# A change to a kernel

A Trainium2 kernel in raw Bass. Each change is traced through the code before it is run; then its result is given, and at the end why.

## The inputs

The reference program's inputs, by name, type and shape:

~~~text
x: float32 [4, 512, 512]
ctx_512: float32 [4, 512, 128]
L0_attn_Wq: float32 [512, 1024]
L0_attn_Wk: float32 [512, 1024]
L0_attn_Wv: float32 [512, 2048]
L0_attn_Wg: float32 [512, 2048]
L0_attn_Ws: float32 [512, 1024]
L0_attn_Wo: float32 [2048, 512]
L0_attn_g_norm_weight: float32 [128]
L0_ffn_gate_w: float32 [1408, 512]
L0_ffn_up_w: float32 [1408, 512]
L0_ffn_down_w: float32 [512, 1408]
L0_ffn_gate_s: float32 [1408]
L0_ffn_up_s: float32 [1408]
L0_ffn_down_s: float32 [512]
~~~

## The kernel

This version passes the check below. Parts that the changes do not touch are left out, as marked.

~~~python
import concourse.bass as bass
from concourse import mybir
from contextlib import ExitStack
F32 = mybir.dt.float32
F32R = mybir.dt.float32r
ALU = mybir.AluOpType
ACT = mybir.ActivationFunctionType
AX = mybir.AxisListType
P = 128
B = 4
T = 512
D = 512
KT = D // P
# ... lines 14 to 17 left out
DK = 64
DV = 128
# ... lines 20 to 25 left out
CHUNK_AT = [0, 512, 1024]
# ... lines 27 to 33 left out
X_SCALE = DH ** -0.5
# ... lines 35 to 38 left out
INTER = 1408
IC = INTER // P
def wait(eng, sem, value):
    if isinstance(value, int) and value <= 0:
        return
    eng.wait_ge(sem, value)
def mm3(pe, out, w, x, start, stop):
    (w_hi, w_lo), (x_hi, x_lo) = w, x
    pe.matmul(out, w_lo, x_hi, start=start, stop=False)
    pe.matmul(out, w_hi, x_lo, start=False, stop=False)
    return pe.matmul(out, w_hi, x_hi, start=False, stop=stop)
class Norm:
    def __init__(self, ctx, nc, name, acc, slots):
# ... lines 52 to 58 left out
        self.stats_ready = ctx.enter_context(nc.semaphore(name + "_stats_ready"))
# ... lines 60 to 68 left out
    def statistics(self, b, slot, tiles=range(TT)):
        for t in tiles:
            done = self.nc.vector.bn_stats(self.stats[:, slot, t, :], self.rows(b, t))
            if t == TT - 1:
                done.then_inc(self.stats_ready, 1)
    def aggregate(self, slot):
        for t in range(TT):
            last = self.nc.vector.bn_aggr(self.mv[:, slot, t, :], self.stats[:, slot, t, :])
        last.then_inc(self.mv_ready, 1)
    def inverse_deviation(self, pool, slot, turn):
        nc = self.nc
        pool.wait_ge(self.mv_ready, turn + 1)
        nc.gpsimd.tensor_tensor(self.rstd[:, slot, :], self.mv[:, slot, :, 1], self.eps[:, :], ALU.add)\
            .then_inc(self.var_ready, 1)
        pool.wait_ge(self.var_ready, turn + 1)
        nc.gpsimd.tensor_tensor(self.rstd[:, slot, :], self.rstd[:, slot, :], self.minus_half[:, :], ALU.pow)\
            .then_inc(self.rstd_ready, 1)
    def apply(self, dve, b, slot, turn, tiles=range(TT)):
        if 0 in tiles:
            dve.wait_ge(self.rstd_ready, turn + 1)
        for t in tiles:
            a = self.rows(b, t)
            self.nc.vector.tensor_scalar(a, a, self.mv[:, slot, t, 0:1], self.rstd[:, slot, t:t + 1],
                                         ALU.subtract, ALU.mult).then_inc(self.done, 1)
def phase_attention(nc, x, Wq, Wk, Wv, Wg, Ws, Wo, gw, acc, ident, norm):
    with ExitStack() as ctx:
        def sb(name, shape, dt=F32):
            return ctx.enter_context(nc.sbuf_tensor("a_" + name, shape, dt))
        def sem(name):
            return ctx.enter_context(nc.semaphore("a_" + name))
# ... lines 99 to 140 left out
        ps = ctx.enter_context(nc.psum_tensor("a_ps", [P, 8, 512], F32))
# ... lines 142 to 146 left out
        HALF = [slice(0, DK), slice(DK, P)]
# ... lines 148 to 157 left out
        xlo_ready = sem("xlo_ready")
# ... lines 159 to 201 left out
        added = sem("added")
# ... lines 203 to 253 left out
        def _(pool):
# ... lines 255 to 286 left out
            def mask_diagonals(n):
# ... lines 288 to 291 left out
                both = causal[:, 0, CHUNK_AT[1]:CHUNK_AT[1] + 2 * P]
# ... lines 293 to 341 left out
        def _(pe):
# ... lines 343 to 352 left out
            def project(m, i, b, pair):
# ... lines 354 to 366 left out
                for k in range(KT):
                    if i in (S, Q, K):
                        w = (S, Q, K).index(i)
                        mm = mm3(pe, bank, (qks_hi[:, k, w, :], qks_lo[:, k, w, :]),
                                 (xT_hi[:, k, b * T:(b + 1) * T], xT_lo[:, k, b * T:(b + 1) * T]), k == 0, k == KT - 1)
                    else:
                        t = b * T + (i - VG) * P
                        mm = mm3(pe, bank, (xT_hi[:, k, t:t + P], xT_lo[:, k, t:t + P]),
                                 (vg_hi[:, k, :], vg_lo[:, k, :]), k == 0, k == KT - 1)
                mm.then_inc(proj_done, 1)
            def blocks(banks, i, col, first, last):
# ... lines 378 to 384 left out
                for h in range(2):
                    mm = pe.matmul(banks[h][:, out], left_hi[HALF[h], i * P:(i + 1) * P], right_hi[HALF[h], first:last],
                                   start=False, stop=True)
                return mm
            def chunks(n):
                wait(pe, diag_masked, n)
                for c in range(2):
                    for i, col, first in CHUNKS[c]:
                        mm = blocks((okb, tb) if c == 1 else ch, i, col, first, T)
                    mm.then_inc(chunk_done, 1)
            def last_chunk(n):
                pe.wait_ge(chunk_act, 2 * n + 1)
                pe.wait_ge(chunk_dve, 4 * n + 1)
                for i, col, first in CHUNKS[2]:
                    mm = blocks(ch, i, col, first, T)
                mm.then_inc(chunk_done, 1)
            def diagonals(n):
                for i in range(TT):
                    mm = blocks(ch, i, i * P, i * P, (i + 1) * P)
                mm.then_inc(diag_done, 1)
            def states(n, j):
                pe.wait_ge(v_ready, 4 * n + 4)
                for i in range(TT - 1):
                    for h in range(2):
                        mm = pe.matmul(tb[HALF[h], i * P:(i + 1) * P], e[:, i, DK * h:DK * (h + 1)],
# ... lines 410 to 415 left out
            def project_out(n, pair):
                pe.wait_ge(wo_ready, pair + 1)
                wait(pe, oTlo_ready, 2 * n)
                for t in range(TT):
                    if t >= 2:
                        wait(pe, added, 4 * (n - 1) + t - 1)
                    for h in range(2):
                        mm = mm3(pe, ob[t % 2], (oT_hi[:, h, t * P:(t + 1) * P], oT_lo[:, h, t * P:(t + 1) * P]),
                                 (wo_hi[:, h, :], wo_lo[:, h, :]), h == 0, h == 1)
                    mm.then_inc(wo_done, 1)
            def slots(n):
                pe.wait_ge(masked, 2 * n + 2)
                pe.wait_ge(chunk_dve, 4 * n + 4)
                for i in range(TT):
                    for h in range(2):
                        mm = pe.matmul(okb[DK * h:DK * (h + 1), i * P:T], e[:, i, DK * h:DK * (h + 1)],
# ... lines 432 to 434 left out
            def values(n, j):
# ... lines 436 to 443 left out
                for t in range(1, TT):
                    for h in range(2):
                        mm = pe.matmul(ob[h][:, t * P:(t + 1) * P], wT[HALF[h], t * P:(t + 1) * P],
# ... lines 447 to 452 left out
            def step(n, p, j, first, last):
                b1, pair1 = (j + 1) % B, p if j < B - 1 else p + 1
# ... lines 455 to 490 left out
            for half in range(2):
                pe.wait_ge(first_x_in[half], 16)
                for k in range(KT):
                    for t in (2 * half, 2 * half + 1):
                        mm = pe.transpose(x_bank(0, k)[:, t * P:(t + 1) * P], acc[:, t, k * P:(k + 1) * P], ident[:, :])
# ... lines 496 to 508 left out
        def _(act):
            def high_x(b):
                for k in range(KT):
                    act.wait_ge(xt_done, b * KT + k + 1)
                    nc.scalar.copy(xT_hi[:, k, b * T:(b + 1) * T], x_bank(b, k)).then_inc(xhi_ready, 1)
            def high_left(src):
                nc.scalar.copy(left_hi[:, :], src).then_inc(left_hi_ready, 1)
            def high_right(src):
                nc.scalar.copy(right_hi[:, :], src).then_inc(right_hi_ready, 1)
            def copy_proj(m, i, b):
# ... lines 519 to 527 left out
                else:
                    nc.scalar.copy(v[:, b % 2, i - VG, :], bank[:, 0:2 * DV]).then_inc(v_ready, 1)
                    wait(act, og_ready, 2 * (m - 1))
                    nc.scalar.activation(gate[:, b % 2, i - VG, :], bank[:, 2 * DV:4 * DV], ACT.Tanh,
                                         scale=0.5).then_inc(tanh_ready, 1)
            def copy_chunks(n):
                act.wait_ge(chunk_done, 3 * n + 1)
                nc.scalar.copy(causal[:, 0, 0:T], ch[0]).then_inc(chunk_act, 1)
                act.wait_ge(chunk_done, 3 * n + 2)
                nc.scalar.copy(causal[:, 0, CHUNK_AT[1]:CHUNK_AT[1] + T], okb).then_inc(chunk_act, 1)
            def copy_oT(n):
                for h in range(2):
                    wait(act, oT_done, 2 * (n - 1) + h + 1)
                    nc.scalar.activation(oT_hi[:, h, :], ob[h], ACT.Copy,
                                         scale=gw_half[:, 0:1]).then_inc(oThi_ready, 1)
            def copy_e(m):
                act.wait_ge(e_done, m + 1)
                nc.scalar.copy(e[:, :, :].rearrange("p i c -> p (i c)"), tb).then_inc(e_ready, 1)
            def step(n, p, j, first, last):
                b1 = (j + 1) % B
# ... lines 548 to 559 left out
                nc.scalar.activation(pv, pv, ACT.Exp, scale=QK_SCALE).then_inc(pv_ready, 1)
# ... lines 561 to 570 left out
                for half in range(2):
                    if half:
                        act.wait_ge(og_ready, 2 * n + 1)
                    for t in range(TT):
                        g = 2 * t + half
                        sq = nc.scalar.activation(squares[:, g, 0:DV], ob[half][:, t * P:(t + 1) * P], ACT.Square,
                                                  scale=DV ** -0.5, accum_out=ss[:, g:g + 1])
# ... lines 578 to 588 left out
        def _(dve):
            def low_x(b):
                for k in range(KT):
                    dve.wait_ge(xhi_ready, b * KT + k + 1)
                    nc.vector.tensor_tensor(xT_lo[:, k, b * T:(b + 1) * T], x_bank(b, k),
                                            xT_hi[:, k, b * T:(b + 1) * T].bitcast(F32), ALU.subtract)\
                        .then_inc(xlo_ready, 1)
# ... lines 596 to 606 left out
            def gating(m, i, b):
                dve.wait_ge(tanh_ready, 4 * m + i)
                nc.vector.scalar_tensor_tensor(out=gate[:, b % 2, i - VG, :], in0=gate[:, b % 2, i - VG, :],
                                               scalar=1.0, in1=pj[(b + i) % 2][:, 2 * DV:4 * DV], op0=ALU.add,
                                               op1=ALU.mult).then_inc(gate_ready, 1)
# ... lines 612 to 619 left out
            def mask_chunks(n):
                for c, h, bank in ((0, 1, ch[1]), (1, 1, tb), (2, 0, ch[0]), (2, 1, ch[1])):
                    dve.wait_ge(chunk_done, 3 * n + c + 1)
                    blocks = CHUNK_LEN[c] // P
                    nc.vector.tensor_tensor(causal[:, h, CHUNK_AT[c]:CHUNK_AT[c] + CHUNK_LEN[c]],
                                            bank[:, 0:CHUNK_LEN[c]],
                                            mask[:, CHUNK_MASK[c]:CHUNK_MASK[c] + blocks, :].rearrange("p a t -> p (a t)"),
                                            ALU.mult).then_inc(chunk_dve, 1)
# ... lines 628 to 641 left out
            def low_oT(n):
                for h in range(2):
                    wait(dve, oThi_ready, 2 * (n - 1) + h + 1)
                    nc.vector.scalar_tensor_tensor(out=oT_lo[:, h, :], in0=ob[h],
                                                   scalar=gw_half[:, 0:1], in1=oT_hi[:, h, :].bitcast(F32),
                                                   op0=ALU.mult, op1=ALU.subtract).then_inc(oTlo_ready, 1)
            def add_out(n, b, tiles):
                for t in tiles:
                    wait(dve, wo_done, 4 * (n - 1) + t + 1)
                    a = acc[:, TT * b + t, :]
                    nc.vector.tensor_tensor(a, a, ob[t % 2], ALU.add).then_inc(added, 1)
            def statistics(n, b):
                dve.wait_ge(added, 4 * n)
                norm.statistics(b, b)
                dve.wait_ge(norm.stats_ready, b + 1)
                norm.aggregate(b)
            def step(n, p, j, first, last):
                b1 = (j + 1) % B
# ... lines 660 to 671 left out
                nc.vector.tensor_tensor(okn, okb, rz[:, :], ALU.mult).then_inc(okn_ready, 1)
# ... lines 673 to 680 left out
                nc.vector.tensor_tensor(pv, scores,
                                        mx[:, :].rearrange("p (g o) -> p g o", o=1).broadcast_to([P, 2 * TT, DK]),
                                        ALU.subtract).then_inc(sub_ready, 1)
# ... lines 684 to 688 left out
                nc.vector.tensor_reduce(rowsum[:, :], pv, AX.X, ALU.add).then_inc(sum_ready, 1)
# ... lines 690 to 692 left out
                nc.vector.tensor_tensor(wT, okb, rz[:, :], ALU.mult).then_inc(wT_ready, 1)
# ... lines 694 to 710 left out
                for half in (1, 0):
# ... lines 712 to 715 left out
                    nc.vector.tensor_tensor(og[:, :, :].rearrange("p (t h) c -> p t h c", h=2)[:, :, half, :],
                                            ob[half].rearrange("p (t c) -> p t c", c=DV),
                                            gate[:, j % 2, :, half * DV:(half + 1) * DV], ALU.mult).then_inc(og_ready, 1)
# ... lines 719 to 734 left out
def phase_cross(nc, ctx_in, acc, ident, norm):
    with ExitStack() as ctx:
        def sb(name, shape, dt=F32):
            return ctx.enter_context(nc.sbuf_tensor("x_" + name, shape, dt))
        def sem(name):
            return ctx.enter_context(nc.semaphore("x_" + name))
# ... lines 741 to 755 left out
        ps = ctx.enter_context(nc.psum_tensor("x_ps", [P, 8, 512], F32))
# ... lines 757 to 759 left out
        trb = ps[:, 7, :]
        HALF = [slice(0, ROWS), slice(ROWS, P)]
# ... lines 762 to 787 left out
        added = sem("added")
# ... lines 789 to 809 left out
        def _(sp):
# ... lines 811 to 834 left out
            def body(b, first, last):
                for q in range(4):
                    if not (last and q > 1):
                        place_keys(b * 4 + q + 2, (q + 2) % 4)
                    if not (last and q == 3):
                        put_max_rows(b * 4 + q + 1, (q + 1) % 4)
                    if not last:
                        get_rows(b * 4 + q + 4, b + 1, q)
                if first:
                    sp.wait_ge(norm.done, TT * B)
            each_batch(sp, body)
        @block.gpsimd
        def _(pool):
# ... lines 848 to 856 left out
            def plus_zero(out, in_):
                return nc.gpsimd.tensor_tensor(out, in_, zero[:, :, :, :].broadcast_to(in_.shape), ALU.add)
            def rounded(out, in_):
                return plus_zero(out.bitcast(F32R), in_)
            def operands(u, b, q):
                wait(pool, opsT_done, TILES * (u - 1))
                pool.wait_ge(keys_in[q % 2], 16 * (2 * b + q // 2 + 1))
                if isinstance(u, int) and u < 3:
# ... lines 865 to 870 left out
                split_rows = not (isinstance(u, int) and u == 0)
# ... lines 872 to 879 left out
                if split_rows:
                    nc.gpsimd.tensor_tensor(x[:, :, :, 2 * DH:3 * DH].bitcast(F32R), rows, x[:, :, :, 0:DH],
                                            ALU.subtract)
                nc.gpsimd.tensor_tensor(k[:, :, :, DH:2 * DH].bitcast(F32R), keys, k[:, :, :, 0:DH], ALU.subtract)\
# ... lines 884 to 886 left out
            def split_max(u, q):
# ... lines 888 to 892 left out
                nc.gpsimd.tensor_tensor(m[:, :, :, 1, :].bitcast(F32R), nm[:, q % 2], m[:, :, :, 0, :], ALU.subtract)\
# ... lines 894 to 902 left out
            def body(b, first, last):
                for q in range(4):
                    u = b * 4 + q
                    if not (last and q == 3):
                        split_max(u + 1, (q + 1) % 4)
                    if not (last and q >= 1):
                        operands(u + 3, b if q == 0 else b + 1, (q + 3) % 4)
                    if q == 0 and not first:
                        norm.inverse_deviation(pool, 0, B + b - 1)
                    if q == 1 and first:
                        norm.inverse_deviation(pool, B - 1, B - 1)
            each_batch(pool, body)
        @block.tensor
        def _(pe):
            def transpose_operands(u, q, i):
                if i == 0:
                    pe.wait_ge(ops_ready, u + 1)
                for t in range(TT):
                    src = kn[:, q % 2, t, :, :] if i == 0 else xq[:, q % 2, t, 2 * (i - 1):2 * i, :]
                    src = src.rearrange("p h r -> p (h r)")
                    mm = pe.transpose(operand_bank(u, i)[:, t * P:(t + 1) * P], src, ident[:, :])
                mm.then_inc(opsT_done, 1)
            def max_scores(u, q, i, par):
# ... lines 926 to 931 left out
                if isinstance(u, int) and u == 0:
                    wait(pe, max_read, turn - 5)
                elif q > 0 or turn > 2:
                    pe.wait_ge(max_read, 32 * u + turn - 2)
                elif turn < 2:
# ... lines 937 to 939 left out
            def transpose_max(u, q):
                pe.wait_ge(mhl_ready, u + 1)
                for t in range(TT):
                    mm = pe.transpose(trb[0:16, t * P:(t + 1) * P],
                                      mhl[:, q % 2, t].rearrange("p a b c -> p (a b c)"), ident[:, :])
                mm.then_inc(mT_done, 1)
# ... lines 946 to 956 left out
            def weighted(u, q, s):
# ... lines 958 to 963 left out
                for i in range(4):
                    mm = pe.matmul(avb[32 * i:32 * (i + 1), :], cv[:, q, t, g, :], prob[:, (s + i // 2) % 4, i % 2, :],
                                   start=(t == 0), stop=(t == TT - 1))
                mm.then_inc(av_done, 1)
            def transpose_weighted(u, g):
                pe.wait_ge(avs_ready, 2 * u + g + 1)
                for t in range(TT):
                    mm = pe.transpose(trb[:, t * P:(t + 1) * P], avs[:, g, t * P:(t + 1) * P], ident[:, :])
                mm.then_inc(avT_done, 1)
# ... lines 973 to 1025 left out
            def body(b, first, last):
                for q in range(4):
                    u = b * 4 + q
                    for s in range(16):
                        turns = [(u + ahead, (q + ahead) % 4, i, par) for ahead, i in max_turns(first, q, s)
                                 if not (last and q + ahead > 3) for par in range(2)]
                        for turn in turns[:1]:
                            max_scores(*turn)
                        scores(u, q, s)
                        for turn in turns[1:]:
                            max_scores(*turn)
                        one_transpose(u, q, s, first, last)
                        if s % 2 and s > 1:
                            weighted(u, q, s - 3)
                        elif s == 1 and not (first and q == 0):
                            weighted(u - 1, (q - 1) % 4, 14)
            each_batch(pe, body)
# ... lines 1043 to 1046 left out
        def _(act):
            def copy_keys(u, q):
                act.wait_ge(opsT_done, TILES * u + 1)
                if isinstance(u, int) and u == 0:
                    for g in range(2):
                        nc.scalar.copy(ks[HALF[1 - g], q, 1, :], operand_bank(u, 0)[HALF[g], :])
                nc.scalar.copy(ks[:, q, 0, :], operand_bank(u, 0)).then_inc(opsT_ready, 1)
            def copy_queries(u, q, i):
                act.wait_ge(opsT_done, TILES * u + i + 1)
                nc.scalar.copy(qs[:, q, i - 1, :], operand_bank(u, i)).then_inc(opsT_ready, 1)
            def copy_max(u, q):
                act.wait_ge(mT_done, u + 1)
                wait(act, mrow_in, 64 * (u - 1))
                nc.scalar.copy(mT[:, q % 2, :], trb[0:16, :]).then_inc(mT_ready, 1)
            def copy_weighted(u, g):
                act.wait_ge(av_done, 8 * u + 4 * g + 4)
                wait(act, avT_done, 2 * u + g - 1)
                nc.scalar.copy(avs[:, g, :], avb).then_inc(avs_ready, 1)
# ... lines 1065 to 1069 left out
            def body(b, first, last):
                for q in range(4):
                    u = b * 4 + q
                    more = not (last and q > 1)
                    for s in range(16):
                        if s == 2 and not (first and q == 0):
                            copy_weighted(u - 1, 1)
                        if s == 10:
                            copy_weighted(u, 0)
                        if s % 2 == 0:
                            wait(act, av_done, 8 * u + s // 2 - 1)
                        for par in (1, 0):
                            act.wait_ge(score_done[par], 16 * u + s + 1)
                            nc.scalar.activation(prob[:, s % 4, par, :], score_bank(q, s, par), ACT.Exp,
                                                 scale=X_SCALE).then_inc(exp_done[par], 1)
                        if s == 0 and not (first and q == 0) and not (last and q == 3):
                            copy_queries(u + 1, (q + 1) % 4, 4)
                        if s == 4 and more:
                            copy_keys(u + 2, (q + 2) % 4)
                        if s in (6, 8) and more:
                            copy_queries(u + 2, (q + 2) % 4, s // 2 - 2)
                        if s == 10 and not (last and q == 3):
                            copy_max(u + 1, (q + 1) % 4)
                        if s == 14 and more:
                            copy_queries(u + 2, (q + 2) % 4, 3)
            each_batch(act, body)
            copy_weighted(UNITS - 1, 1)
        @block.vector
        def _(dve):
# ... lines 1099 to 1105 left out
            def normalise(u, g):
                dve.wait_ge(avT_done, 2 * u + g + 1)
                rows = trb.rearrange("p (t h c) -> p t h c", t=TT, h=4)
                nc.vector.reciprocal(rec[:, g, :, :], rows[:, :, :, DH]).then_inc(rec_ready, 1)
                dve.wait_ge(rec_ready, 2 * u + g + 1)
                nc.vector.tensor_tensor(avn[:, g], rows[:, :, :, 0:DH],
                                        rec[:, g].rearrange("p t (h o) -> p t h o", o=1).broadcast_to([P, TT, 4, DH]),
                                        ALU.mult).then_inc(avn_ready, 1)
            def add(u, b, q, g):
                dve.wait_ge(avn_ready, 2 * u + g + 1)
                a = acc[:, bass.ds(b * TT, TT), P * q + 64 * g:P * q + 64 * (g + 1)]
                nc.vector.tensor_tensor(a, a, avn[:, g].rearrange("p t h c -> p t (h c)"), ALU.add).then_inc(added, 1)
# ... lines 1118 to 1121 left out
            nc.vector.tensor_tensor(xq[:, 0, :, :, 2 * DH:3 * DH].bitcast(F32R), rows, xq[:, 0, :, :, 0:DH],
                                    ALU.subtract).then_inc(first_ready, 1)
# ... lines 1124 to 1127 left out
            def body(b, first, last):
                for q in range(4):
                    u = b * 4 + q
                    for s in range(16):
                        stats_unit, use_unit = q == int(first), q == int(first) + 1
                        norm_of = (B - 1, B - 1, B - 1) if first else (b - 1, 0, B + b - 1)
                        if stats_unit and s == 6 and not first:
                            dve.wait_ge(added, 2 * u)
                        if stats_unit and s == 14:
                            dve.wait_ge(norm.stats_ready, norm_of[2] + 1)
                        for ahead, i in max_turns(first, q, s):
                            if not (last and q + ahead > 3):
                                reduce_max(u + ahead, (q + ahead) % 4, i)
                        if s == 3 and not (first and q == 0):
                            normalise(u - 1, 1)
                        if s == 4 and not (first and q == 0):
                            add(u - 1, b if q else b - 1, (q - 1) % 4, 1)
                        if stats_unit and s in (6, 8, 10, 12):
                            norm.statistics(*norm_of[:2], tiles=[s // 2 - 3])
                        if stats_unit and s == 14:
                            norm.aggregate(norm_of[1])
                        if use_unit and s in (6, 8, 10, 12):
                            norm.apply(dve, *norm_of, tiles=[s // 2 - 3])
                        if s == 13:
                            normalise(u, 0)
                        if s == 14:
                            add(u, b, q, 0)
            each_batch(dve, body)
            normalise(UNITS - 1, 1)
            add(UNITS - 1, B - 1, 3, 1)
def phase_ffn(nc, gate_w, up_w, down_w, gate_s, up_s, down_s, out, acc, ident, norm):
    with ExitStack() as ctx:
        def sb(name, shape, dt=F32):
            return ctx.enter_context(nc.sbuf_tensor("f_" + name, shape, dt))
        def sem(name):
            return ctx.enter_context(nc.semaphore("f_" + name))
        xT_hi = sb("xT_hi", [P, KT, B * T], F32R)
        xT_lo = sb("xT_lo", [P, KT, B * T], F32R)
# ... lines 1166 to 1181 stand in the diff
        ps = ctx.enter_context(nc.psum_tensor("f_ps", [P, 8, 512], F32))
# ... lines 1183 to 1192 stand in the diff
        scales_ready = sem("scales_ready")
        raw_gu_in = sem("raw_gu_in")
        raw_down_in = sem("raw_down_in")
        down_scaled = sem("down_scaled")
        scale_now = sem("scale_now")
        xt_done = sem("xt_done")
        xhi_ready = sem("xhi_ready")
        xlo_ready = sem("xlo_ready")
        guT_done = sem("guT_done")
        downT_done = sem("downT_done")
        gu_hi_ready = sem("gu_hi_ready")
        gu_lo_ready = sem("gu_lo_ready")
        down_hi_ready = sem("down_hi_ready")
        down_lo_ready = sem("down_lo_ready")
        gu_done = sem("gu_done")
        tanh_ready = sem("tanh_ready")
        silu_ready = sem("silu_ready")
        h_ready = sem("h_ready")
        h_hi_ready = sem("h_hi_ready")
        h_lo_ready = sem("h_lo_ready")
        down_done = sem("down_done")
# ... lines 1214 to 1224 stand in the diff
                sp.dma_start(raw_down[:, :, :],
                             down_w[:, bass.ts(c, P)].rearrange("(k p) i -> p k i", p=P)).then_inc(raw_down_in, 16)
                for w, m in enumerate((gate_w, up_w)):
                    sp.dma_start(raw_gu[:, w, :], m[bass.ts(c, P), :]).then_inc(raw_gu_in, 16)
            sp.dma_start(ds[:, :], down_s.rearrange("(c p) -> p c", p=P),
                         allow_slow_non_contiguous=True).then_inc(ds_in, 16)
            load(0)
            for scale, m in ((gs_half, gate_s), (us, up_s)):
                sp.dma_start(scale[:, :], m.rearrange("(c p) -> p c", p=P),
                             allow_slow_non_contiguous=True).then_inc(scales_in, 16)
            with sp.Fori(1, IC) as c:
# ... lines 1236 to 1238 left out
            for b in range(B):
                for half in range(2):
                    sp.wait_ge(norm.done, TT * (2 * B + b) + 2 * half + 2)
                    tiles = slice(TT * b + 2 * half, TT * b + 2 * half + 2)
                    sp.dma_start(out[b, 2 * P * half:2 * P * (half + 1)].rearrange("(t p) d -> p t d", p=P),
                                 acc[:, tiles, :]).then_inc(stored, 16)
            sp.wait_ge(stored, 2 * 16 * B)
        @block.gpsimd
        def _(pool):
            nc.gpsimd.memset(half[:, :], 0.5).then_inc(half_ready, 1)
            def scale_down(c):
                pool.wait_ge(raw_down_in, 16 * (c + 1))
                wait(pool, downT_done, c)
                nc.gpsimd.tensor_tensor(down[:, :, :], raw_down[:, :, :],
                                        ds[:, :].rearrange("p (k o) -> p k o", o=1).broadcast_to([P, KT, P]),
# ... lines 1254 to 1260 stand in the diff
            pool.wait_ge(half_ready, 1)
            pool.wait_ge(scales_in, 32)
            nc.gpsimd.tensor_tensor(gs_half[:, :], gs_half[:, :], half[:, :], ALU.mult).then_inc(scales_ready, 1)
# ... lines 1264 to 1277 stand in the diff
                pe.wait_ge(raw_gu_in, 32 * (c + 1))
# ... lines 1279 to 1285 stand in the diff
                    for k in range(KT):
                        mm = pe.transpose(trb[w][:, k * P:(k + 1) * P], raw_gu[:, w, k * P:(k + 1) * P], ident[:, :])
                    mm.then_inc(guT_done, 1)
            def transpose_down(c):
                pe.wait_ge(down_scaled, c + 1)
                pe.wait_ge(gu_lo_ready, 2 * c + 1)
                for k in range(KT):
                    mm = pe.transpose(trb[0][:, k * P:(k + 1) * P], down[:, k, :], ident[:, :])
                mm.then_inc(downT_done, 1)
            def gate_up(v, c, b, x_batch=None):
                if x_batch is not None:
                    transpose_x(x_batch, (0, 1))
                pe.wait_ge(gu_lo_ready, 2 * c + 2)
                wait(pe, h_ready, v - 1)
                for w in range(2):
# ... lines 1301 to 1320 stand in the diff
            def transpose_x(b, tiles):
                if b == B - 1 and 0 in tiles:
                    pe.wait_ge(norm.done, TT * 2 * B)
                    pe.wait_ge(added, TT)
                for k in tiles:
                    u = b * KT + k
                    if u == KT:
                        pe.wait_ge(down_lo_ready, 1)
                    if b:
                        wait(pe, xlo_ready, u - 1)
                    for t in range(TT):
                        mm = pe.transpose(x_bank(b, k)[:, t * P:(t + 1) * P], acc[:, TT * b + t, k * P:(k + 1) * P],
                                          ident[:, :])
                    mm.then_inc(xt_done, 1)
            transpose_x(0, range(KT))
            transpose_gu(0)
# ... lines 1337 to 1375 stand in the diff
                    nc.scalar.copy(xT_hi[:, k, b * T:(b + 1) * T], x_bank(b, k)).then_inc(xhi_ready, 1)
            high_x(0)
            high_gu(0)
            high_down(0)
# ... lines 1380 to 1428 stand in the diff
                if last:
                    dve.wait_ge(added, 4 * v + TT)
                    norm.statistics(b, b, [TT - 1])
            def low_x(b):
                for k in range(KT):
                    dve.wait_ge(xhi_ready, b * KT + k + 1)
                    nc.vector.tensor_tensor(xT_lo[:, k, b * T:(b + 1) * T], x_bank(b, k),
                                            xT_hi[:, k, b * T:(b + 1) * T].bitcast(F32), ALU.subtract)\
                        .then_inc(xlo_ready, 1)
            low_x(0)
            low_gu(0)
            low_down(0)
            dve.wait_ge(scales_ready, 2)
            take_scales(0)
            low_x(1)
            norm.statistics(B - 1, 0)
# ... lines 1445 to 1469 stand in the diff
        ident = ctx.enter_context(nc.sbuf_tensor("ident", [P, P], F32))
        norm = Norm(ctx, nc, "norm", acc, B)
        phase_attention(nc, x, Wq, Wk, Wv, Wg, Ws, Wo, gw, acc, ident, norm)
        phase_cross(nc, ctx_in, acc, ident, norm)
        phase_ffn(nc, gate_w, up_w, down_w, gate_s, up_s, down_s, out, acc, ident, norm)
_INS = ['x', 'ctx_512', 'L0_attn_Wq', 'L0_attn_Wk', 'L0_attn_Wv', 'L0_attn_Wg', 'L0_attn_Ws', 'L0_attn_Wo',
        'L0_attn_g_norm_weight', 'L0_ffn_gate_w', 'L0_ffn_up_w', 'L0_ffn_down_w', 'L0_ffn_gate_s', 'L0_ffn_up_s',
        'L0_ffn_down_s']
_OUTS = [((4, 512, 512), 'float32')]
def kernel(**inputs):
# ... lines 1480 to 1495 left out
~~~

## The check

Each version is built for the chip and then run in the instruction-level simulator with its race detector on. The run must end, and the outputs must be finite and agree with the reference within bounds. A version can fail by a data race, a semaphore race, a deadlock, NaN or inf, wrong values, a read of memory that it has not written, or a refusal by the build. The simulator fills memory that was never written with NaN and refuses most reads of bytes that still belong to an earlier tile.

## Change 1, to the kernel above

~~~diff
--- before.py
+++ after.py
@@ -1166,16 +1166,16 @@
         raw_gu = sb("raw_gu", [P, 2, D])
         raw_down = sb("raw_down", [P, KT, P])
         down = sb("down", [P, KT, P])
-        gu_hi = sb("gu_hi", [P, 2, D], F32R)
-        gu_lo = sb("gu_lo", [P, 2, D], F32R)
-        down_hi = sb("down_hi", [P, D], F32R)
-        down_lo = sb("down_lo", [P, D], F32R)
+        gu_his = sb("gu_hi", [P, 2, 2, D], F32R)
+        gu_los = sb("gu_lo", [P, 2, 2, D], F32R)
+        down_his = sb("down_hi", [P, 2, D], F32R)
+        down_los = sb("down_lo", [P, 2, D], F32R)
         gs_half = sb("gs_half", [P, IC])
         us = sb("us", [P, IC])
         both = sb("both", [P, IC])
         ds = sb("ds", [P, KT])
         half = sb("half", [P, IC])
-        now = sb("now", [P, 2])
+        nows = sb("now", [P, 2, 2])
         h = sb("h", [P, 2, T])
         h_hi = sb("h_hi", [P, 2, T], F32R)
         h_lo = sb("h_lo", [P, 2, T], F32R)
@@ -1183,10 +1183,18 @@
         gub = [[ps[:, 0, :], ps[:, 1, :]], [ps[:, 2, :], ps[:, 3, :]]]
         dnb = [ps[:, 4, :], ps[:, 5, :]]
         trb = [ps[:, 6, :], ps[:, 7, :]]
+        LAST = IC - 1
+        PAIRED = 4 * (IC - 2)
+        def spare(c):
+            return 1 if isinstance(c, int) and c == LAST - 1 else 0
         def x_bank(b, k):
             return gub[k // 2][k % 2] if b == 0 else trb[k % 2]
-        def down_bank(b, t):
-            return trb[t - 2] if b < 2 and t >= 2 else dnb[t % 2]
+        def side(v, b):
+            return v % 2 if paired(v) else b % 2
+        def paired(v):
+            return isinstance(v, int) and v >= PAIRED
+        def down_bank(v, b, t):
+            return trb[t - 2] if b < 2 and t >= 2 and not paired(v) else dnb[t % 2]
         ds_in = sem("ds_in")
         scales_in = sem("scales_in")
         half_ready = sem("half_ready")
@@ -1214,11 +1222,20 @@
         added = sem("added")
         stored = sem("stored")
         block = ctx.enter_context(nc.Block())
-        def each_chunk(eng, body):
-            body(0, True, False)
-            with eng.Fori(1, IC - 1) as c:
-                body(c, False, False)
-            body(IC - 1, False, True)
+        def each_visit(eng, visit):
+            def chunk(c):
+                for b in range(B):
+                    end = isinstance(c, int) and c == IC - 3 and b == B - 1
+                    c1, b1 = (c, b + 1) if b < B - 1 else (c + 1, 0)
+                    visit(c * B + b, c, b, c1, b1, c + 1 if b == 2 else LAST if end else None,
+                          c + 1 if b == 3 else None)
+            chunk(0)
+            with eng.Fori(1, IC - 3) as c:
+                chunk(c)
+            chunk(IC - 3)
+            for b in range(B):
+                visit(PAIRED + 2 * b, IC - 2, b, LAST, b, None, LAST if b == 0 else None)
+                visit(PAIRED + 2 * b + 1, LAST, b, IC - 2 if b < B - 1 else None, b + 1, None, None)
         @block.sync
         def _(sp):
             def load(c):
@@ -1254,7 +1271,7 @@
                                         ALU.mult).then_inc(down_scaled, 1)
             def low_h(v, b):
                 pool.wait_ge(h_hi_ready, v + 1)
-                nc.gpsimd.tensor_tensor(h_lo[:, b % 2, :], h[:, b % 2, :], h_hi[:, b % 2, :].bitcast(F32),
+                nc.gpsimd.tensor_tensor(h_lo[:, side(v, b), :], h[:, side(v, b), :], h_hi[:, side(v, b), :].bitcast(F32),
                                         ALU.subtract).then_inc(h_lo_ready, 1)
             pool.wait_ge(ds_in, 16)
             scale_down(0)
@@ -1264,14 +1281,14 @@
             pool.wait_ge(scales_ready, 1)
             nc.gpsimd.tensor_tensor(both[:, :], gs_half[:, :], us[:, :], ALU.mult).then_inc(scales_ready, 1)
             norm.inverse_deviation(pool, 0, 2 * B - 1)
-            def body(c, first, last):
-                for b in range(B):
-                    low_h(c * B + b, b)
-                    if b == 0 and not last:
-                        scale_down(c + 1)
-                    if last:
-                        norm.inverse_deviation(pool, b, 2 * B + b)
-            each_chunk(pool, body)
+            def visit(v, c, b, c1, b1, next_gu, next_down):
+                if isinstance(c, int) and c == IC - 2 and b:
+                    norm.inverse_deviation(pool, b - 1, 2 * B + b - 1)
+                low_h(v, b)
+                if b == 0 and not (isinstance(c, int) and c == LAST):
+                    scale_down(c + 1)
+            each_visit(pool, visit)
+            norm.inverse_deviation(pool, B - 1, 3 * B - 1)
         @block.tensor
         def _(pe):
             def transpose_gu(c):
@@ -1279,7 +1296,7 @@
                 for w in range(2):
                     if w == 0:
                         wait(pe, down_lo_ready, c)
-                        if not (isinstance(c, int) and c == 0):
+                        if not (isinstance(c, int) and c in (0, LAST)):
                             pe.wait_ge(added, 4 * (4 * c - 2))
                     else:
                         wait(pe, gu_lo_ready, 2 * c)
@@ -1301,20 +1318,23 @@
                     if w == 1 and x_batch is not None:
                         transpose_x(x_batch, (2, 3))
                     for k in range(KT):
-                        mm = mm3(pe, gub[b % 2][w],
-                                 (gu_hi[:, w, k * P:(k + 1) * P], gu_lo[:, w, k * P:(k + 1) * P]),
+                        mm = mm3(pe, gub[side(v, b)][w],
+                                 (gu_his[:, spare(c), w, k * P:(k + 1) * P], gu_los[:, spare(c), w, k * P:(k + 1) * P]),
                                  (xT_hi[:, k, b * T:(b + 1) * T], xT_lo[:, k, b * T:(b + 1) * T]), k == 0, k == KT - 1)
                     mm.then_inc(gu_done, 1)
             def project_down(v, c, b, next_chunk=None):
                 pe.wait_ge(down_lo_ready, c + 1)
                 pe.wait_ge(h_lo_ready, v + 1)
                 for t in range(TT):
-                    if b >= 2 or b == 0 and t < 2:
+                    if paired(v):
+                        pe.wait_ge(added, 4 * v + t - 1)
+                    elif b >= 2 or b == 0 and t < 2:
                         wait(pe, added, 4 * v + t - (3 if b == 2 and t < 2 else 1))
                     elif b == 1:
                         pe.wait_ge(added, 4 * v + t - 3)
                     s = slice(t * P, (t + 1) * P)
-                    mm3(pe, down_bank(b, t), (h_hi[:, b % 2, s], h_lo[:, b % 2, s]), (down_hi[:, :], down_lo[:, :]),
+                    mm3(pe, down_bank(v, b, t), (h_hi[:, side(v, b), s], h_lo[:, side(v, b), s]),
+                        (down_his[:, spare(c), :], down_los[:, spare(c), :]),
                         True, True).then_inc(down_done, 1)
                     if t == 0 and next_chunk is not None:
                         transpose_gu(next_chunk)
@@ -1337,39 +1357,39 @@
             transpose_down(0)
             pe.wait_ge(xlo_ready, KT)
             gate_up(0, 0, 0, 1)
-            def body(c, first, last):
-                for b in range(B):
-                    v = c * B + b
-                    if first and b < B - 1:
-                        pe.wait_ge(xlo_ready, (b + 2) * KT)
-                    if b == 3 and not last:
-                        transpose_down(c + 1)
-                    if not (last and b == 3):
-                        gate_up(v + 1, c if b < 3 else c + 1, (b + 1) % B, b + 2 if first and b < 2 else None)
-                    if first and b < 2:
-                        pe.wait_ge(xlo_ready, (b + 3) * KT)
-                    project_down(v, c, b, c + 1 if b == 2 and not last else None)
-            each_chunk(pe, body)
+            def visit(v, c, b, c1, b1, next_gu, next_down):
+                first = isinstance(c, int) and c == 0
+                if first and b < B - 1:
+                    pe.wait_ge(xlo_ready, (b + 2) * KT)
+                if next_down is not None:
+                    transpose_down(next_down)
+                if c1 is not None:
+                    gate_up(v + 1, c1, b1, b + 2 if first and b < 2 else None)
+                if first and b < 2:
+                    pe.wait_ge(xlo_ready, (b + 3) * KT)
+                project_down(v, c, b, next_gu)
+            each_visit(pe, visit)
         @block.scalar
         def _(act):
             def high_gu(c):
                 for w in range(2):
                     act.wait_ge(guT_done, 2 * c + w + 1)
-                    nc.scalar.copy(gu_hi[:, w, :], trb[w]).then_inc(gu_hi_ready, 1)
+                    nc.scalar.copy(gu_his[:, spare(c), w, :], trb[w]).then_inc(gu_hi_ready, 1)
             def high_down(c):
                 act.wait_ge(downT_done, c + 1)
-                wait(act, down_done, 16 * c)
-                nc.scalar.copy(down_hi[:, :], trb[0]).then_inc(down_hi_ready, 1)
+                if not (isinstance(c, int) and c == LAST - 1):
+                    wait(act, down_done, 16 * (c - 1 if isinstance(c, int) and c == LAST else c))
+                nc.scalar.copy(down_his[:, spare(c), :], trb[0]).then_inc(down_hi_ready, 1)
             def tanh(v, c, b):
                 act.wait_ge(gu_done, 2 * v + 1)
                 wait(act, h_lo_ready, v - 1)
                 wait(act, scale_now, c + 1)
-                nc.scalar.activation(h[:, b % 2, :], gub[b % 2][0], ACT.Tanh, scale=now[:, 0:1])\
+                nc.scalar.activation(h[:, side(v, b), :], gub[side(v, b)][0], ACT.Tanh, scale=nows[:, spare(c), 0:1])\
                     .then_inc(tanh_ready, 1)
             def high_h(v, b):
                 act.wait_ge(h_ready, v + 1)
                 wait(act, down_done, 4 * (v - 1))
-                nc.scalar.copy(h_hi[:, b % 2, :], h[:, b % 2, :]).then_inc(h_hi_ready, 1)
+                nc.scalar.copy(h_hi[:, side(v, b), :], h[:, side(v, b), :]).then_inc(h_hi_ready, 1)
             def high_x(b):
                 for k in range(KT):
                     act.wait_ge(xt_done, b * KT + k + 1)
@@ -1380,49 +1400,50 @@
             high_x(1)
             tanh(0, 0, 0)
             high_h(0, 0)
-            def body(c, first, last):
-                for b in range(B):
-                    v = c * B + b
-                    if first and b < 2:
-                        high_x(b + 2)
-                    if not (last and b == 3):
-                        tanh(v + 1, c if b < 3 else c + 1, (b + 1) % B)
-                    if b == 2 and not last:
-                        high_gu(c + 1)
-                    if not (last and b == 3):
-                        high_h(v + 1, (b + 1) % B)
-                    if b == 3 and not last:
-                        high_down(c + 1)
-            each_chunk(act, body)
+            def visit(v, c, b, c1, b1, next_gu, next_down):
+                if isinstance(c, int) and c == 0 and b < 2:
+                    high_x(b + 2)
+                if c1 is not None:
+                    tanh(v + 1, c1, b1)
+                if next_gu is not None and next_down is None:
+                    high_gu(next_gu)
+                if c1 is not None:
+                    high_h(v + 1, b1)
+                if next_down is not None:
+                    high_down(next_down)
+                    if next_gu is not None:
+                        high_gu(next_gu)
+            each_visit(act, visit)
         @block.vector
         def _(dve):
             def low_gu(c, which=(0, 1)):
                 for w in which:
                     dve.wait_ge(gu_hi_ready, 2 * c + w + 1)
-                    nc.vector.tensor_tensor(gu_lo[:, w, :], trb[w], gu_hi[:, w, :].bitcast(F32), ALU.subtract)\
+                    nc.vector.tensor_tensor(gu_los[:, spare(c), w, :], trb[w], gu_his[:, spare(c), w, :].bitcast(F32), ALU.subtract)\
                         .then_inc(gu_lo_ready, 1)
             def low_down(c):
                 dve.wait_ge(down_hi_ready, c + 1)
-                nc.vector.tensor_tensor(down_lo[:, :], trb[0], down_hi[:, :].bitcast(F32), ALU.subtract)\
+                nc.vector.tensor_tensor(down_los[:, spare(c), :], trb[0], down_his[:, spare(c), :].bitcast(F32), ALU.subtract)\
                     .then_inc(down_lo_ready, 1)
             def inner(v, c, b):
                 dve.wait_ge(tanh_ready, v + 1)
-                nc.vector.scalar_tensor_tensor(out=h[:, b % 2, :], in0=h[:, b % 2, :], scalar=1.0,
-                                               in1=gub[b % 2][0], op0=ALU.add, op1=ALU.mult).then_inc(silu_ready, 1)
+                k = side(v, b)
+                nc.vector.scalar_tensor_tensor(out=h[:, k, :], in0=h[:, k, :], scalar=1.0,
+                                               in1=gub[k][0], op0=ALU.add, op1=ALU.mult).then_inc(silu_ready, 1)
                 dve.wait_ge(silu_ready, v + 1)
                 dve.wait_ge(gu_done, 2 * v + 2)
-                nc.vector.scalar_tensor_tensor(out=h[:, b % 2, :], in0=gub[b % 2][1], scalar=now[:, 1:2],
-                                               in1=h[:, b % 2, :], op0=ALU.mult, op1=ALU.mult).then_inc(h_ready, 1)
+                nc.vector.scalar_tensor_tensor(out=h[:, k, :], in0=gub[k][1], scalar=nows[:, spare(c), 1:2],
+                                               in1=h[:, k, :], op0=ALU.mult, op1=ALU.mult).then_inc(h_ready, 1)
             def take_scales(c):
-                nc.vector.tensor_copy(now[:, 0:1], gs_half[:, bass.ds(c, 1)])
-                nc.vector.tensor_copy(now[:, 1:2], both[:, bass.ds(c, 1)]).then_inc(scale_now, 1)
+                nc.vector.tensor_copy(nows[:, spare(c), 0:1], gs_half[:, bass.ds(c, 1)])
+                nc.vector.tensor_copy(nows[:, spare(c), 1:2], both[:, bass.ds(c, 1)]).then_inc(scale_now, 1)
             def add_out(v, b, next_chunk=None, last=False):
                 for t in range(TT):
                     if next_chunk is not None and t in (1, 2):
                         low_gu(next_chunk, (t - 1,))
                     dve.wait_ge(down_done, 4 * v + t + 1)
                     a = acc[:, TT * b + t, :]
-                    nc.vector.tensor_tensor(a, a, down_bank(b, t), ALU.add).then_inc(added, 1)
+                    nc.vector.tensor_tensor(a, a, down_bank(v, b, t), ALU.add).then_inc(added, 1)
                     if last and t:
                         dve.wait_ge(added, 4 * v + t)
                         norm.statistics(b, b, [t - 1])
@@ -1445,25 +1466,35 @@
             dve.wait_ge(norm.stats_ready, 2 * B)
             norm.aggregate(0)
             inner(0, 0, 0)
-            def body(c, first, last):
-                for b in range(B):
-                    v = c * B + b
-                    if first and b == 0:
-                        norm.apply(dve, B - 1, 0, 2 * B - 1)
-                    if first and b < 2:
-                        low_x(b + 2)
-                    if b == 3 and not last:
-                        take_scales(c + 1)
-                    if not (last and b == 3):
-                        inner(v + 1, c if b < 3 else c + 1, (b + 1) % B)
-                    add_out(v, b, c + 1 if b == 2 and not last else None, last)
-                    if b == 3 and not last:
-                        low_down(c + 1)
-                    if last:
-                        dve.wait_ge(norm.stats_ready, 2 * B + b + 1)
-                        norm.aggregate(b)
-                        norm.apply(dve, b, b, 2 * B + b)
-            each_chunk(dve, body)
+            def finish(b):
+                dve.wait_ge(norm.stats_ready, 2 * B + b + 1)
+                norm.aggregate(b)
+            def visit(v, c, b, c1, b1, next_gu, next_down):
+                first, before_last = isinstance(c, int) and c == 0, isinstance(c, int) and c == IC - 2
+                if first and b == 0:
+                    norm.apply(dve, B - 1, 0, 2 * B - 1)
+                if first and b < 2:
+                    low_x(b + 2)
+                if paired(v) and b:
+                    if before_last:
+                        dve.wait_ge(added, 4 * v)
+                        norm.statistics(b - 1, b - 1)
+                        finish(b - 1)
+                    else:
+                        norm.apply(dve, b - 1, b - 1, 2 * B + b - 1)
+                if next_down is not None:
+                    take_scales(next_down)
+                if c1 is not None:
+                    inner(v + 1, c1, b1)
+                if next_down is not None and next_gu is not None:
+                    low_down(next_down)
+                add_out(v, b, next_gu, c1 is None)
+                if next_down is not None and next_gu is None:
+                    low_down(next_down)
+                if c1 is None:
+                    finish(b)
+                    norm.apply(dve, b, b, 2 * B + b)
+            each_visit(dve, visit)
 def decoder_layer(nc, x, ctx_in, Wq, Wk, Wv, Wg, Ws, Wo, gw, gate_w, up_w, down_w, gate_s, up_s, down_s, out):
     with ExitStack() as ctx:
         acc = ctx.enter_context(nc.sbuf_tensor("acc", [P, NTT, D], F32))
~~~

### Trace

1. Hunks in order.
- Buffers: `gu_his`, `gu_los`, `down_his`, `down_los` and `nows` gain a two-way slot axis.
- Helpers: `spare`, `side`, `paired`, and `down_bank` taking `v`. IC = 1408/128 = 11, so LAST = 10 and PAIRED = 36; `spare` is 1 only for int c = 9.
- `each_visit`: chunk 0, a loop over c = 1..7, chunk 8, then visits 36..43 alternating chunks 9 and 10 per batch.
- Pool: `low_h` by `side`; `inverse_deviation` moves to visits 38, 40, 42 and one after the end.
- PE: `transpose_gu(10)` drops its `added` wait; matmuls use slots; `project_down` gains a paired wait.
- ACT: slots, a new `down_done` bound, and `high_gu(10)` after `high_down(9)`.
- DVE: slots, `low_down(9)` moved before `add_out`, and norm work in the paired visits.

2. Early and middle trips. In the loop c and v are not ints, so `spare` gives 0, `side` gives b % 2 and `paired` is false. For b = 2, `next_gu` is c+1; for b = 3, `next_down` is c+1. Each engine's order equals the removed body's. Chunk 8 is int, v = 32..35, unpaired. Its b = 2 visit passes next_gu = 9; its b = 3 visit passes next_gu = 10, next_down = 9, c1 = 9. These trips keep their old shape.

3. Visit 34 on PE. `gate_up(35)` runs, then the t = 0 down matmul, then `transpose_gu(9)`, waiting for down_lo_ready 9, added 4·34 = 136 and gu_lo_ready 18. The last users of `trb` as down banks are visits 32 and 33, which end at added 136. ACT fills `gu_his` slot 1, unused until then.

4. Visit 35: can chunk 10's transposes overwrite live `trb`, now without an `added` wait? PE issues `transpose_down(9)` (gu_lo_ready 19, so trb[0] is read out), `gate_up(36)` (gu_lo_ready 20), the t = 0 matmul, then `transpose_gu(10)`. For w = 0 it waits for down_lo_ready 10, so both readers of trb[0] have finished, since DVE's subtraction waits on ACT's copy. For w = 1 it waits for gu_lo_ready 20. Visits 34 and 35 use only `dnb`, and step 3 covers the earlier adds. The dropped wait is unnecessary here.

5. Does that deadlock? down_lo_ready 10 comes from DVE's `low_down(9)`, after `take_scales(9)` and `inner(36)`. `inner(36)` needs `tanh(36)` (gu_done 73, h_lo_ready 35, scale_now 10) and gu_done 74, all from `gate_up(36)`, issued before the blocked transpose. ACT then runs `high_h(36)` (down_done 140, visits 0..34) and `high_down(9)`, whose `down_done` wait is skipped because slot 1 is fresh. Were `low_down` still after `add_out(35)`, `low_gu(10)` inside it would close a cycle; the branch `if next_down is not None and next_gu is not None` places it first. ACT's order, high_down(9) then high_gu(10), agrees. In `add_out(35)` the t = 1 `low_gu` needs guT_done 21, before PE's t = 1 matmul; t = 2 and 3 need added 141 and 142, from DVE's t = 0 and 1. All advance.

6. Slot 0 overwrites. `high_gu(10)` overwrites `gu_his` slot 0, last read by `gate_up(35)`. Its guT_done 21 comes from a PE transpose issued after that; the Trainium skill states that matmuls complete in program order. `high_down(10)` waits for `down_done` 16·9 = 144, all of visits 0..35, the last readers of `down_his` slot 0. Its `low_down(10)` follows down_hi_ready 11.

7. Visit 36. `transpose_down(10)` needs down_scaled 11: Pool's visit 36 does `low_h(36)` (h_hi_ready 37, produced in ACT's visit 35) and `scale_down(10)` (downT_done 10). It also needs gu_lo_ready 21, from `add_out(35)`. `gate_up(37)` needs gu_lo_ready 22 and h_ready 36. It writes gub[1], last consumed by inner(35), h number 36. `take_scales(10)` overwrites `nows` slot 0 after inner(35), which itself followed tanh(35). `tanh(37)` waits for scale_now 11. No read meets an unwritten slot.

8. Paired parity. Visits 35, 36, 37 have sides 1, 0, 1, continuing to 43 on side 1. For v = 37, `tanh` waits for h_lo_ready 36, so h[1] of visit 35 has been read; `high_h` waits for down_done 144, so h_hi[1] and h_lo[1] are free; Pool writes h_lo after h_hi_ready 38. For v = 38, gate_up waits for h_ready 37, freeing gub[0] of visit 36. All two-deep waits use v, so the batch repeat does not matter.

9. Paired down banks. All four t use dnb[t % 2]; the wait is `added` 4v + t − 1. For v = 37, t = 0: 147, which is visit 36's t = 2 add, the bank's previous reader. t = 1: 148; t = 2: 149, visit 37's t = 0 add. Bank overlap with DVE is excluded.

10. Same acc tile in consecutive visits. Visit 37 adds into batch 0 only four adds after visit 36. The Trainium skill warns that DVE issue order alone does not make a read after write safe. Is anything else ordering it? Add (36, t) is number 145 + t; PE's matmul (37, t) waits for added 147 + t, and DVE waits for that matmul via `down_done`. The path through PE orders them for all t.

11. Norm tail. In visit 38 DVE waits for added 152, covering visits 36 and 37, then takes statistics of batch 0: stats_ready goes from 8 to 9, matching `finish(0)`'s 2B+1. mv_ready becomes 9; Pool's visit 38 waits for exactly that with turn 8. Visit 39 applies after rstd_ready 9. Visits 40/41 and 42/43 repeat with 10 and 11. Visit 43 takes batch 3 tile by tile with added waits 172 + t, then 176; `finish(3)` needs 12, and Pool's final turn is 11, so rstd_ready is 12. The applies run in batch order 0..3, giving `norm.done` 36, 40, 44, 48, as the store loop expects.

12. Can Pool's earlier wait block the pipeline? At visit 38 it waits on DVE after add_out(37), which needs low_h(37), already issued, and inner(38), which needs tanh(38) with h_lo_ready 37. `low_h(38)` comes later, and project_down(38) only follows. Visits 40 and 42 have the same shape, so no cycle forms.

13. Space and operands. Growth is 12 KiB + 8 bytes per partition; acc, the two xT tensors and the shown buffers total about 140 KiB, far below 208. The indexed slices remain [P, D], [P, P] or [P, 1], all starting at partition 0.

14. Loads. The waits before `load(c)` inside the loop (1236 to 1238) are left out. Chunk 9's raw_gu is consumed at visit 34 and its raw_down at visit 32, both before chunk 10 is needed, so nothing printed points to a block.

15. Weighing. No fault was found. The riskiest access is `transpose_gu(10)` into `trb` in visit 35 while chunk 9's down weights are there; `wait(pe, down_lo_ready, c)` with c = 10 closes it, and the moved `low_down(9)` keeps that wait satisfiable. The forecast is a pass, with the unseen load waits as remaining doubt.

Verdict before the run: it passes the check (chance of passing: 88 in 100).

### Result

The version passed the check. It also gave the right result on a Trainium2 chip.

## Why change 1 passed

A near version deadlocked:

~~~text
DeadlockException: Deadlock detected!
simulate(): machine quiescent with 63 timeline(s) still parked — deadlock:
  core 0 I-19019: parked on SemWait { wait: SyncWait { sync_type: semaphore, id: 105, ant_name: Some("norm_done"), wait_mode: sem_ge_imm, wait_value: Some(34), wait_reg: None }, receive_overhead_ns: 0 }
  core 0 I-19112: parked on SemWait { wait: SyncWait { sync_type: semaphore, id: 225, ant_name: Some("f_h_hi_ready"), wait_mode: sem_ge_imm, wait_value: Some(38), wait_reg: None }, receive_overhead_ns: 35 }
[cut]
~~~

From that version to this one:

~~~diff
--- before.py
+++ after.py
@@ -1187,5 +1187,5 @@
         PAIRED = 4 * (IC - 2)
         def spare(c):
-            return 1 if isinstance(c, int) and c == LAST else 0
+            return 1 if isinstance(c, int) and c == LAST - 1 else 0
         def x_bank(b, k):
             return gub[k // 2][k % 2] if b == 0 else trb[k % 2]
@@ -1378,6 +1378,6 @@
             def high_down(c):
                 act.wait_ge(downT_done, c + 1)
-                if spare(c) == 0:
-                    wait(act, down_done, 16 * c)
+                if not (isinstance(c, int) and c == LAST - 1):
+                    wait(act, down_done, 16 * (c - 1 if isinstance(c, int) and c == LAST else c))
                 nc.scalar.copy(down_his[:, spare(c), :], trb[0]).then_inc(down_hi_ready, 1)
             def tanh(v, c, b):
@@ -1487,6 +1487,8 @@
                 if c1 is not None:
                     inner(v + 1, c1, b1)
+                if next_down is not None and next_gu is not None:
+                    low_down(next_down)
                 add_out(v, b, next_gu, c1 is None)
-                if next_down is not None:
+                if next_down is not None and next_gu is None:
                     low_down(next_down)
                 if c1 is None:
~~~

The tightest place is visit 35, where chunk 9's down weights and chunk 10's gate/up weights are both prepared while chunk 8's last `project_down` is unfinished. After its t = 0 matmul, PE enters `transpose_gu(10)`, whose `wait(pe, down_lo_ready, c)` asks for 10. That count comes from `low_down(9)`, which needs `high_down(9)`.

In the near version chunk 9 used slot 0, so ACT waited for `down_done` 16·9 = 144. PE could reach only 141, because t = 1 to 3 stood behind the transpose. That closes a cycle. `low_down(9)` also stood after `add_out(35)`, which needs those same matmuls, a second cycle.

The message fits. Pool lacks `f_h_hi_ready` 38, which `high_h(37)` gives in ACT's visit 36, so ACT is likely stopped in visit 35 after `high_h(36)`. The store waits for `norm_done` 34 = 4·8 + 2, far downstream. ACT's and PE's own entries are cut.

Here `spare` gives chunk 9 the fresh slot 1, `if not (isinstance(c, int) and c == LAST - 1):` skips the wait, and `low_down(next_down)` precedes `add_out`. Chunk 10's down weights reuse slot 0 only after 16·(10 − 1) = 144, in visit 36, when nothing holds visit 35 back. The rule, that a wait must not depend on work queued behind it, comes from the code's in-order streams and the message.

The trace in hindsight. Step 5 decided it: it found both the skipped `down_done` wait and the moved `low_down(9)`, and it foresaw the second cycle. Step 6 closed the reuse of `down_his` slot 0 at 144.

Step 2 is false where it says of trips including visit 35, "These trips keep their old shape": visit 35 gains next_gu = 10, `high_gu(10)` after `high_down(9)`, and `low_down(9)` before `add_out(35)`. Steps 1 and 5 state this correctly. In step 5, "all from `gate_up(36)`" is true only of gu_done 73 and 74: h_lo_ready 35 comes from Pool's `low_h(34)` and scale_now 10 from DVE's `take_scales(9)`, neither of which waits for the blocked transpose.

Step 14 rested on the left-out load waits; the pass settles that they do not block in the simulator. The result also says that this version came out right on the chip; no run of the near version on a chip is shown.

To carry over. When a pipeline's last chunks are prepared earlier into a spare slot, check which chunk gets the fresh slot, and that no wait on the preparing path asks for matmuls queued behind the transpose that depends on that path.
